# A change to a kernel

A Trainium2 kernel in raw Bass. Each change is traced through the code before it is run; then its result is given, and at the end why.

## The inputs

The reference program's inputs, by name, type and shape:

~~~text
L0_attn_x: float32 [8, 512, 128]
L0_attn_norm_w: float32 [128]
L0_attn_in_proj_w: float32 [772, 128]
L0_attn_conv_w: float32 [256, 1, 4]
L0_attn_conv_b: float32 [256]
L0_attn_A_log: float32 [4]
L0_attn_D: float32 [4]
L0_attn_dt_bias: float32 [4]
L0_attn_out_proj_w: float32 [128, 256]
L0_ffn_Wg: float32 [8, 128]
L0_ffn_W1: float32 [8, 512, 128]
L0_ffn_b1: float32 [8, 512]
L0_ffn_Wo: float32 [128, 256]
L0_ffn_bo: float32 [128]
L1_attn_ln_w: float32 [128]
L1_attn_ln_b: float32 [128]
L1_attn_Wh: float32 [128, 512]
L1_attn_bh: float32 [512]
L1_attn_Wqk: float32 [128, 128]
L1_attn_bqk: float32 [128]
L1_attn_qk_w: float32 [4, 128]
L1_attn_qk_b: float32 [4, 128]
L1_attn_rel_table: float32 [32]
L1_attn_Wout: float32 [256, 128]
L1_attn_bout: float32 [128]
L1_ffn_w_gate: int32 [384, 128]
L1_ffn_w_up: int32 [384, 128]
L1_ffn_w_down: int32 [128, 384]
~~~

## The kernel

This version passes the check below. Parts that the changes do not touch are left out, as marked.

~~~python
import concourse.bass as bass
from concourse import mybir
from contextlib import ExitStack
ALU = mybir.AluOpType
ACT = mybir.ActivationFunctionType
AX = mybir.AxisListType
F32 = mybir.dt.float32
F32R = mybir.dt.float32r
BF16 = mybir.dt.bfloat16
I32 = mybir.dt.int32
U32 = mybir.dt.uint32
P = 128
SEQS, TOK = 8, 512
CH = TOK // P
NT = SEQS * CH
HEADS, HD = 4, 64
INNER = HEADS * HD
EXPERTS, HID = 8, 256
GROUP = 32
FFN = 384
# ... lines 21 to 25 left out
GTILES = tuple(2 * n // P + EXPERTS - 1 for n in GCAP)
# ... lines 27 to 30 left out
AHEAD = 4
# ... lines 32 to 37 left out
def build(nc, x_in, vectors, rows, in_wT, W1T, b1, squares, W4, b4, Wff, out):
    ctx = ExitStack()
    with ctx:
        def sb(name, shape, dt=F32):
            return ctx.enter_context(nc.sbuf_tensor(name, shape, dt))
        def sem(name):
            return ctx.enter_context(nc.semaphore(name))
        X = sb("X", [P, SEQS, CH, P])
# ... lines 46 to 51 stand in the diff
        ident = sb("ident", [P, P])
        identb = sb("identb", [P, P], BF16)
        zero = sb("zero", [P, P])
        onesb = sb("onesb", [P, P], BF16)
        earlier = sb("earlier", [P, P], BF16)
# ... lines 57 to 79 left out
        alog, dtb, table = shared[:, 0:4], shared[:, 4:8], shared[0:GROUP, 8:40]
        bo_rows, bout_rows = shared[:, 40:168], shared[:, 168:296]
        out_weights = sb("out_weights", [P, 6, P])
        w_out, w_o, w_att = (out_weights[:, 2 * k:2 * k + 2] for k in range(3))
# ... lines 84 to 91 left out
        wff, wdn = wffn[:, 0:2 * FFN], wffn[:, 2 * FFN:].rearrange("p (m n) -> p m n", m=3)
# ... lines 93 to 96 left out
        add = sb("add", [P, CH, P])
        z_cols, near, before = w_in[:, 0:TOK], w_in[:, TOK:TOK + P], w_in[:, TOK + P:TOK + 2 * P]
# ... lines 99 to 108 left out
        offset = sb("offset", [P, SEQS, CH])
        wsquare = sb("wsquare", [P, SEQS, CH])
        rtemp = sb("rtemp", [P, 2, CH])
        means = sb("means", [P, 4, SEQS, CH])
# ... lines 113 to 124 left out
        both = sb("both", [P, SEQS, CH])
# ... lines 126 to 129 left out
        z1 = sb("z1", [P, CH, P])
        rstats_t = sb("rstats_t", [P, CH, 6])
# ... lines 132 to 139 left out
        def sb(name, shape, dt=F32):
            return early.enter_context(nc.sbuf_tensor(name, shape, dt))
# ... lines 142 to 174 left out
        def sb(name, shape, dt=F32):
            return ctx.enter_context(nc.sbuf_tensor(name, shape, dt))
        ZT_hi = [sb(f"ZT_hi{k}", [P, TOK], F32R) for k in range(2)]
        ZT_lo = [sb(f"ZT_lo{k}", [P, TOK], F32R) for k in range(2)]
        slot_zs = sb("slot_zs", [P, AHEAD, TOK])
        slot_z = [slot_zs[:, k].rearrange("p (c d) -> p c d", c=CH) for k in range(AHEAD)]
# ... lines 181 to 195 left out
        og = slot_zs[:, 0:2]
        sg = slot_g[:, 0:6].rearrange("p (m two) d -> p m (two d)", m=3)
        hf = [shared_buf[:, k * 3 * TOK:(k + 1) * 3 * TOK].rearrange("p (m t) -> p m t", m=3) for k in range(2)]
        last_add = slot_g[:, 6:8].rearrange("p a (b d) -> p (a b) d", b=2)
        x_loaded, w1_loaded, weights_loaded, rel_written, rel_loaded = (
            sem(n) for n in ("x_loaded", "w1_loaded", "weights_loaded", "rel_written", "rel_loaded"))
        consts, fillers = sem("consts"), sem("fillers")
        set_v, set_t, set_a, set_g = sem("set_v"), sem("set_t"), sem("set_a"), sem("set_g")
        parts_written, rows_moved, out_stored = sem("parts_written"), sem("rows_moved"), sem("out_stored")
        x_new, stats_made, mv_made, scale_made, z_made = (
            sem(n) for n in ("x_new", "stats_made", "mv_made", "scale_made", "z_made"))
        zT_made, hi_made, lo_made = sem("zT_made"), sem("hi_made"), sem("lo_made")
        pool_step = sem("pool_step")
        resB_made, resB_tile, resC_made, rstats_made, rmv_made = (
            sem(n) for n in ("resB_made", "resB_tile", "resC_made", "rstats_made", "rmv_made"))
        fold_made, folded, w1hi_made, w1lo_made, dt_made = (
            sem(n) for n in ("fold_made", "folded", "w1hi_made", "w1lo_made", "dt_made"))
        step_v, step_a = sem("step_v"), sem("step_a")
        expA_made, cum_in_psum, cum_copied, parts_made, partsT_in_psum, shifted_made, wlo_made, resD_made = (
# ... lines 215 to 220 stand in the diff
            sem("A_" + n) for n in ("proj", "tap", "conv", "bc", "th", "xc", "tz", "gz"))
        G_made, T_made, D_made, E_made, M_made, dtx_made, btok_made, wdtx_made = (
            sem("A_" + n) for n in ("G", "T", "D", "E", "M", "dtx", "btok", "wdtx"))
        Y_made, y1_made, y_made, S_made, sd_made, st_made, YT_made, yf_made, yg_made, out_made = (
            sem("A_" + n) for n in ("Y", "y1", "y", "S", "sd", "st", "YT", "yf", "yg", "out"))
        logits_made, lg_read, gate_v, gate_a, pick_made, rank_made, rk_read, dest_made, z_cols_made, below_made, z_cols_T = (
            sem("G_" + n) for n in ("logits", "lg", "gate_v", "gate_a", "pick", "rank", "rk", "dest", "z_cols", "below", "z_cols_T"))
        table_v, table_made, back_made, cleared = sem("table_v"), sem("table_made"), sem("back_made"), [sem(f"cleared{g}") for g in range(2)]
        scattered = [sem(f"scattered{k}") for k in range(4)]
        slot_loaded = [sem(f"slot_loaded{k}") for k in range(AHEAD)]
        slot_stored = [sem(f"slot_stored{k}") for k in range(4)]
        zvar_made, zpow_made, rvar_made, rpow_made, ln_step = (
            sem(n) for n in ("zvar", "zpow", "rvar", "rpow", "ln_step"))
        slotT_made, slot_hi, slot_lo, h_made, tanh_made, g_made = (
            sem("S_" + n) for n in ("slotT", "hi", "lo", "h", "tanh", "g"))
        gathered = [sem(f"gathered{k}") for k in range(CH)]
        acc_made, accT_in_psum, accT_made, moe_made = (sem("B_" + n) for n in ("acc", "accTp", "accT", "moe"))
        cproj_made, cact_made, var_made, s1_made, s2_made, lkT_made, lkt_made, att_made = (
            sem("C_" + n) for n in ("proj", "act", "var", "s1", "s2", "lkT", "lkt", "att"))
        kv_made, kvs_made, o_made, og_made, cout_made, cz_made, czb_made = (
            sem("C_" + n) for n in ("kv", "kvs", "o", "og", "out", "cz", "czb"))
        gu_made, sg_made, hf_made, dn_made = (
            sem("D_" + n) for n in ("gu", "sg", "hf", "dn"))
        block = ctx.enter_context(nc.Block())
        def cols(c):
            return slice(c * P, (c + 1) * P)
        NEARLY, NLOADS = 4, 4
        DCREDIT = 3
# ... lines 249 to 263 left out
        QUADS = [(g, q) for g in range(2) for q in range((GTILES[g] + 3) // 4)]
        def quad_tiles(g, q):
            return range(4 * q, min(4 * q + 4, GTILES[g]))
        def quad_loads(n):
            return 16 * sum(len(quad_tiles(*QUADS[m])) for m in range(n % AHEAD, n + 1, AHEAD))
        def quad_end(n):
            g, q = QUADS[n]
            return GFIRST[g] + quad_tiles(g, q)[-1] + 1
# ... lines 272 to 285 left out
        def z_ring(stage, i):
            return {0: 0, 1: i % 4, 2: i % 2, 3: 0}[stage]
# ... lines 288 to 298 stand in the diff
        @block.sync
        def _(sp):
            def x_pair(j):
                sp.dma_start(X[:].rearrange("p (j two) c d -> p j (two c) d", two=2)[:, j],
                             x_pairs[j].rearrange("(c p) d -> p c d", p=P)).then_inc(x_loaded, 16)
            def w1_pair(j):
                sp.dma_start(w1.rearrange("p (j two) n -> p j two n", two=2)[:, j],
# ... lines 306 to 308 left out
            def next_x(j):
                sp.wait_ge(x_loaded, 16 * j)
                x_pair(j)
            def next_w1(j):
                sp.wait_ge(w1_loaded, 16 * j)
                w1_pair(j)
            x_pair(0)
            for dst, src in ((columns[:], vectors), (w_in[:], in_wT), (shared[:], rows.to_broadcast([P, 296])),
                             (b1r.rearrange("p e n -> p (e n)"), b1)):
                sp.dma_start(dst, src).then_inc(early_loaded, 16)
# ... lines 319 to 322 left out
            for dst, src in ((out_weights[:], squares.rearrange("k p n -> p k n")), (w4[:], W4), (b4r[:], b4),
                             (wffn_i, Wff)):
                sp.dma_start(dst, src).then_inc(weights_loaded, 16)
# ... lines 326 to 328 left out
            sp.wait_ge(fillers, 1)
            sp.wait_ge(parts_made, 6)
            sp.dma_start(parts_scratch.rearrange("(p q n) -> p q n", q=3, n=P), cpartsT).then_inc(parts_written, 16)
            sp.wait_ge(parts_written, 16)
            sp.dma_start(parts[0:3 * HEADS, :, :], parts_scratch.rearrange("(t r n) -> r t n", r=3 * HEADS, n=P))\
              .then_inc(rows_moved, 16)
            sp.wait_ge(shifted_made, 2 + len(set(BUCKETS[16:])))
            sp.dma_start(scratch.rearrange("(p n) -> p n", n=65), shifted[:]).then_inc(rel_written, 16)
            sp.wait_ge(rel_written, 16)
            sp.wait_ge(fillers, 1)
# ... lines 339 to 346 left out
            def rows_ready(g):
                sp.wait_ge(table_made, g + 1)
                sp.wait_ge(cleared[g], 16 * (GROWS[g] // CLEAR))
                for k in range(4):
                    sp.wait_ge(scattered[k], 2 * CH * 16 * (g + 1))
            def load_quad(n):
                g, q = QUADS[n]
                if n >= AHEAD:
                    sp.wait_ge(slotT_made, n - AHEAD + 1)
                tiles = quad_tiles(g, q)
# ... lines 357 to 359 left out
                for j, first in zip(tiles, firsts):
                    sp.dma_start(slot_z[n % AHEAD][:, j % 4],
                                 z_rows[g].rearrange("r d -> (r d)")[bass.ds(first, P * P)].rearrange("(p d) -> p d", d=P))\
                      .then_inc(slot_loaded[n % AHEAD], 16)
            def store_pair(g, j, many):
                r = ring(g, j)
                sp.wait_ge(g_made, GFIRST[g] + j + many)
                sp.dma_start(g_rows[g][j * P:(j + many) * P, :].rearrange("(k p) d -> p k d", p=P),
                             slot_g[:, r % 8:r % 8 + many]).then_inc(slot_stored[r // 2 % 4], 16)
            rows_ready(0)
            for n in range(AHEAD):
                load_quad(n)
            for n, (g, q) in enumerate(QUADS):
                for j in quad_tiles(g, q):
                    if j % 2 == 1 or j == GTILES[g] - 1:
                        store_pair(g, j - j % 2, 1 + j % 2)
                    if j == min(4 * q + 2, GTILES[g] - 1) and n + AHEAD < len(QUADS):
# ... lines 377 to 386 stand in the diff
            pool.memset(negavg, -1.0 / P).then_inc(set_g, 1)
# ... lines 388 to 392 left out
            pool.affine_select(out=ident[:], in_=ident[:], compare_op=ALU.not_equal, fill=1.0, base=0,
# ... lines 394 to 399 left out
            pool.tensor_copy(identb[:], ident[:]).then_inc(consts, 1)
            def scales(i, done):
                pool.wait_ge(mv_made, (i + 1) * CH)
                pool.wait_ge(scale_made, i)
                pool.wait_ge(xs_made, i)
                m, v = mv[:, :, 0], mv[:, :, 1]
                pool.tensor_scalar(negmean[:], m, -1.0, None, ALU.mult).then_inc(pool_step, 1)
                pool.tensor_scalar(vars_t[:, 0], v, LN_EPS, None, ALU.add).then_inc(pool_step, 1)
                pool.tensor_scalar(vars_t[:, 1], v, 1.0 + RMS_EPS, LN_EPS * RMS_EPS, ALU.mult, ALU.add)\
                    .then_inc(pool_step, 1)
                pool.wait_ge(pool_step, done + 3)
                pool.wait_ge(z_made, i * CH)
                pool.tensor_tensor(rstds[:], vars_t[:], mhalf[:], ALU.pow).then_inc(pool_step, 1)
                pool.wait_ge(pool_step, done + 4)
                pool.tensor_tensor(shift[:], negmean[:], rstds[:, 1], ALU.mult).then_inc(scale_made, 1)
                pool.tensor_copy(x_rstd[:, i, :], rstds[:, 0]).then_inc(xs_made, 1)
                return done + 4
# ... lines 417 to 422 left out
            def res_power(stage, i):
                pool.wait_ge(rvar_made, RES_AT[stage, i] + 1)
                pool.tensor_tensor(rtemp[:, 0] if stage == 2 else res_rstd[:, i], rvar[:], mhalf[:, 0], ALU.pow)\
                    .then_inc(rpow_made, 1)
# ... lines 427 to 580 left out
            def lastD(i):
                pool.wait_ge(ladd_made, (i + 1) * CH)
                pool.tensor_tensor(X[:, i], X[:, i], last_add, ALU.add).then_inc(x_final, 1)
# ... lines 584 to 595 left out
        def _(act):
# ... lines 597 to 601 left out
            def z(stage, i, tiles=range(CH)):
                n = stage * SEQS + i
                if tiles[0] == 0:
                    act.wait_ge(scale_made, n + 1)
                    if stage == 1:
                        act.wait_ge(zT_made, SEQS)
                        if i > 3:
                            act.wait_ge(z_cols_T, i - 3)
                            act.wait_ge(scattered[i % 4], 2 * CH * 16)
                    elif stage == 2 and i < 2:
                        act.wait_ge(z_cols_T, SEQS)
                        act.wait_ge(scattered[i], 2 * CH * 16 * 2)
                    else:
                        act.wait_ge(zT_made, HI_AT[stage] + (i - 1 if stage == 2 else i))
                dst = Zr[z_ring(stage, i)]
                k = 1 if stage in (0, 2) else 0
                for c in tiles:
                    act.activation(dst[:, c], X[:, i, c], ACT.Identity, bias=shift[:, c:c + 1],
                                   scale=rstds[:, k, c:c + 1]).then_inc(z_made, 1)
            def input_z(i, c, made):
                act.activation(z1[:, c], X[:, i, c], ACT.Identity, bias=x_shift[:, i, c:c + 1],
                               scale=x_rstd[:, i, c:c + 1]).then_inc(made, 1)
# ... lines 624 to 657 left out
            act.activation(sm[:, 2], sm[:, 1], ACT.Exp, scale=-1.0).then_inc(step_a, 1)
            def tapA(i, half):
                act.wait_ge(proj_made, i * 6 + half + 1)
                act.wait_ge(xc_made, i * 2)
                act.activation(u[:, half], bank(half), ACT.Identity, bias=convb[:, half:half + 1],
                               scale=convw[:, half, 3:4]).then_inc(tap_made, 1)
                if half == 1:
                    act.wait_ge(conv2_made, i * 3)
                    for k in range(1, 4):
                        act.activation(taps[k - 1], bank(1), ACT.Identity,
                                       scale=convw[:, 1, 3 - k:4 - k]).then_inc(taps_made, 1)
# ... lines 669 to 682 left out
            def bcA(i, n, par):
# ... lines 684 to 689 left out
                act.activation((Bf, Cf[par])[n][:], bank(n), ACT.Copy).then_inc(bc_made, 1)
            def tzA(i, half, par, free):
                act.wait_ge(proj_made, i * 6 + 5 + half)
# ... lines 693 to 698 stand in the diff
                    if i * 3 + c > 1:
                        act.wait_ge(S_made, i * 3 + c - 1)
                    act.activation(Btok[:, (i * 3 + c) % 2], bank(3)[:, INNER:INNER + P], ACT.Copy).then_inc(btok_made, 1)
                act.wait_ge(D_made, i * CH + c + 1)
                act.wait_ge(Y_made, i * CH + max(c - 1, 0))
                act.activation(Edec[:, c % 2].rearrange("p h i -> p (h i)"), bank(4), ACT.Exp).then_inc(E_made, 1)
            def stepA(i, c, par, first=False, last=False):
# ... lines 706 to 710 left out
                if c == 0:
# ... lines 712 to 714 left out
                    act.activation(ytok[:, 0], bank(6)[:, 0:INNER], ACT.Copy).then_inc(y_made, 1)
                    act.wait_ge(S_made, i * 3 + 1)
                    act.activation(St, bank(7)[:, 0:INNER], ACT.Copy).then_inc(st_made, 1)
# ... lines 718 to 740 left out
            for n, (h, w) in enumerate(((wff_hi, wff), (w4_hi, w4s))):
                act.wait_ge(set_v, (7, 9)[n])
                act.activation(h[:], w[:], ACT.Copy).then_inc(set_a, 1)
# ... lines 744 to 746 left out
            def slot_halves(n):
                act.wait_ge(slotT_made, n + 1)
                if n > 1:
                    act.wait_ge(h_made, quad_end(n - 2))
                act.activation(ZT_hi[n % 2][:], bank(4), ACT.Copy).then_inc(slot_hi, 1)
            def slot_tanh(n):
                act.wait_ge(h_made, n + 1)
                if n >= 4:
                    act.wait_ge(g_made, n - 3)
                act.activation(half_tanh[:, n % 4], bank(H_BANKS[n % 4])[:, HID:2 * HID], ACT.Tanh, scale=0.5).then_inc(tanh_made, 1)
# ... lines 757 to 766 left out
            for n, (g, q) in enumerate(QUADS):
                for j in quad_tiles(g, q):
                    if j == 4:
                        weights_exp(g)
                    if g == 0 and 0 < j and j % 2 == 0 and NT + j // 2 - 1 < GATE_END:
                        gate(NT + j // 2 - 1, 0)
                    slot_tanh(GFIRST[g] + j)
                    if j % 4 == 1 and n + 1 < len(QUADS):
                        slot_halves(n + 1)
                    if g == 1 and j - 2 in MOE_AT:
                        accT_copy(MOE_AT.index(j - 2), 6)
# ... lines 778 to 784 stand in the diff
                    act.wait_ge(var_made, i * 4)
                    act.activation(qkf[:], bank(2), ACT.Silu).then_inc(cact_made, 1)
                elif n in (1, 4):
                    k = 1 if n == 1 else 0
                    if not isinstance(i, int) or i > 0:
                        act.wait_ge(o_made, (i - 1) * 2)
                    act.activation(vt[par][:, 2 * k:2 * k + 2, :], bank(3 + k).rearrange("p (c n) -> p c n", c=2),
                                   ACT.Silu).then_inc(cact_made, 1)
                else:
                    if not isinstance(i, int) or i > 0:
                        act.wait_ge(og_made, (i - 1) * 2)
                    act.activation(gt[par][:, n - 2], bank(n - 2), ACT.Silu).then_inc(cact_made, 1)
            def kvC(i, c):
                act.wait_ge(kv_made, i * 3 + c + 1)
                act.wait_ge(o_made, i * 2)
                act.activation(kvs[:, c], bank(3)[:, 0:HID], ACT.Copy, scale=1.0 / GROUP).then_inc(kvs_made, 1)
            def siluD(i, m):
                act.wait_ge(gu_made, i * 3 + m + 1)
                act.wait_ge(hf_made, i * 3 + m + 1)
                act.activation(sg[:, m], bank(GATE_BANKS[m]), ACT.Silu, scale=1.0 / 127).then_inc(sg_made, 1)
            def stageC(i, par, last=False):
# ... lines 806 to 809 left out
                act.activation(lkt[:].rearrange("p c d -> p (c d)"), bank(2), ACT.Copy).then_inc(lkt_made, 1)
# ... lines 811 to 830 left out
                if not last:
                    siluC(i + 1, 1 - par, 3)
                act.wait_ge(resC_made, i)
                for c in range(CH):
                    input_z(i, c, cz_made)
                if not last:
                    siluC(i + 1, 1 - par, 1)
                    siluC(i + 1, 1 - par, 4)
                j = i + 2
# ... lines 840 to 846 stand in the diff
            def residD(i):
# ... lines 848 to 857 stand in the diff
                    residD(i - 1)
            stageD(0, 0, first=2)
            stageD(1, 1, first=1)
            for i in range(2, SEQS - 3, 2):
                stageD(i, 0)
# ... lines 863 to 869 stand in the diff
            def ln_op(ins):
                steps_ln[0] += 1
                ins.then_inc(ln_step, 1)
            def stats(stage, i):
                bn_stats(stage, i)
                bn_aggr(stage, i)
            def scales(stage, i):
                n = stage * SEQS + i
                dve.wait_ge(zpow_made, n - SEQS + 1)
                dve.wait_ge(z_made, n * CH)
                k = 1 if stage == 2 else 0
                if stage == 3:
                    dve.scalar_tensor_tensor(shift[:], mv[:, :, 0], -1.0, rstds[:, k], ALU.mult, ALU.mult)\
                       .then_inc(scale_made, 1)
                else:
                    ln_op(dve.scalar_tensor_tensor(prod[:], mv[:, :, 0], -1.0, rstds[:, k], ALU.mult, ALU.mult))
                    dve.wait_ge(ln_step, steps_ln[0])
                    dve.tensor_scalar(shift[:], prod[:], 1.0, None, ALU.add).then_inc(scale_made, 1)
                if stage == 2:
                    dve.tensor_copy(x_rstd[:, i], rstds[:, 0]).then_inc(xs_made, 1)
                    dve.scalar_tensor_tensor(x_shift[:, i], mv[:, :, 0], -1.0, rstds[:, 0], ALU.mult, ALU.mult)\
                       .then_inc(xs_made, 1)
            def bn_stats(stage, i):
                n = stage * SEQS + i
                dve.wait_ge(mv_made, n * CH)
                if stage > 0:
                    dve.wait_ge(x_new, n - SEQS + 1)
                for c in range(CH):
                    dve.bn_stats(stats_t[:, c], X[:, i, c]).then_inc(stats_made, 1)
# ... lines 899 to 911 left out
            def x_add(stage, i):
                n = RES_AT[stage, i]
                dve.wait_ge(rpow_made, n + 1)
                if stage == 2:
                    ln_op(dve.tensor_tensor(res_rstd[:, i], rtemp[:, 0], weight[:, i], ALU.mult))
                    dve.wait_ge(ln_step, steps_ln[0])
                for c in range(CH):
                    ins = dve.scalar_tensor_tensor(X[:, i, c], RES[:, i, c], res_rstd[:, i, c:c + 1], X[:, i, c],
                                                   ALU.mult, ALU.add)
                ins.then_inc(x_new, 1)
                constant(stage, i)
# ... lines 923 to 932 left out
            def lo(stage, i, dst, src):
                dve.wait_ge(hi_made, HI_AT[stage] + i + 1)
                dve.tensor_tensor(dst, bank(5), src.bitcast(F32), ALU.subtract).then_inc(lo_made, 1)
            def rstats(stage, i):
                rbn_stats(stage, i)
                rbn_aggr(stage, i)
# ... lines 939 to 951 left out
            def rbn_aggr(stage, i):
                n = RES_AT[stage, i]
                dve.wait_ge(rstats_made, (n + 1) * CH)
                dve.wait_ge(rpow_made, n)
                for c in range(CH):
                    dve.bn_aggr(rmv[:, c], rstats_t[:, c]).then_inc(rmv_made, 1)
                dve.wait_ge(rmv_made, (n + 1) * CH)
                ln_op(dve.tensor_copy(means[:, stage - 1, i], rmv[:, :, 0]))
                if stage == 2:
                    ln_op(dve.tensor_tensor(wsquare[:, i], weight[:, i], weight[:, i], ALU.mult))
                    dve.wait_ge(ln_step, steps_ln[0])
                    ln_op(dve.tensor_tensor(wsquare[:, i], wsquare[:, i], rmv[:, :, 1], ALU.mult))
                    dve.wait_ge(ln_step, steps_ln[0])
                    dve.tensor_scalar(rvar[:], wsquare[:, i], LN_EPS, None, ALU.add).then_inc(rvar_made, 1)
                else:
                    dve.tensor_scalar(rvar[:], rmv[:, :, 1], LN_EPS, None, ALU.add).then_inc(rvar_made, 1)
# ... lines 968 to 1034 left out
            def slot_table(g, part):
# ... lines 1036 to 1039 left out
                left, right = z1[:].rearrange("p c d -> p (c d)"), add[:].rearrange("p c d -> p (c d)")
# ... lines 1041 to 1227 left out
            def decayed(i, c):
                dve.wait_ge(E_made, i * CH + c + 1)
                dve.wait_ge(G_made, i + 1)
                dve.tensor_tensor(Mdec[:, c % 2], Edec[:, c % 2],
                                  bank(5)[:, cols(c)].unsqueeze(1).to_broadcast([P, HEADS, P]), ALU.mult)\
                   .then_inc(M_made, 1)
            def residA(t, i, c):
                dve.wait_ge(out_made, t + 1)
                dve.wait_ge(YT_made, min(t + 2, NT))
                dve.wait_ge(xs_made, i + 1)
                dve.scalar_tensor_tensor(RES[:, i, c], X[:, i, c], x_rstd[:, i, c:c + 1], bank(2)[:, 2 * P:3 * P],
                                         ALU.mult, ALU.add).then_inc(resA_made, 1)
            def yfA(t, c, par, ring):
                dve.wait_ge(YT_made, t + 1)
                if ring:
                    dve.wait_ge(out_made, t - 1)
# ... lines 1244 to 1249 stand in the diff
                    chunk_in(i, c + 1)
                    decayed(i, c + 1)
# ... lines 1252 to 1261 left out
                    dve.wait_ge(y1_made, i * 3 + c)
                    dve.tensor_tensor(ytok[:, c % 2], ytok[:, c % 2], bank(6)[:, 0:INNER], ALU.add).then_inc(y_made, 1)
# ... lines 1264 to 1269 stand in the diff
                if not (first and c == 0):
                    yfA(t - 1, (c + 3) % CH, par if c > 0 else 1 - par, not (first and c < 3))
# ... lines 1272 to 1293 left out
            decayed(0, 0)
            dve.wait_ge(consts, 13)
# ... lines 1296 to 1306 stand in the diff
                if r > 7:
                    dve.wait_ge(slot_stored[r // 2 % 4], 16 * (r // 8))
                dve.scalar_tensor_tensor(slot_g[:, r % 8], half_tanh[:, n % 4], 1.0, bank(H_BANKS[n % 4])[:, 0:HID],
# ... lines 1310 to 1317 left out
            def residB_tile(t):
                i, c = divmod(t, CH)
                dve.wait_ge(moe_made, t + 1)
                ins = dve.scalar_tensor_tensor(RES[:, i, c], bo_rows[:], both[:, i, c:c + 1], bank(MOE_BANKS[t % 2])[:, 0:P],
                                               ALU.mult, ALU.add)
                ins.then_inc(resB_tile, 1)
            def residB(i, b):
                dve.wait_ge(moe_made, (i + 1) * CH)
                for c in range(CH):
# ... lines 1327 to 1333 stand in the diff
            residA(NT - 1, SEQS - 1, CH - 1)
            for n, (g, q) in enumerate(QUADS):
                for j in quad_tiles(g, q):
                    if g == 0 and 0 < j and NT + j // 2 - 1 < GATE_END:
                        if j % 2 == 0:
                            gate(NT + j // 2 - 1, 0)
                            gate(NT + j // 2 - 1, 1)
                        elif j > 2:
                            gate(NT + j // 2 - 1, 2)
# ... lines 1343 to 1348 left out
                    if j % 4 == 1 and n + 1 < len(QUADS):
                        slot_rest(n + 1)
# ... lines 1351 to 1353 left out
                        residB_tile(MOE_AT.index(j - 5))
                    if g == 1 and j in (26, 34):
# ... lines 1356 to 1374 stand in the diff
                    dve.wait_ge(o_made, (i - 1) * 2)
                for k in (2, 0, 3, 1):
                    dve.tensor_scalar(qv[par][:, k], qkf[:], qkw[:, k:k + 1], qkb[:, k:k + 1], ALU.mult, ALU.add)\
                       .then_inc(var_made, 1)
# ... lines 1379 to 1385 stand in the diff
                dve.scalar_tensor_tensor(hf[par][:, m], bank(UP_BANKS[m]), 1.0 / (127 * 127), sg[:, m],
                                         ALU.mult, ALU.mult).then_inc(hf_made, 1)
            def stageC(i, par, last=False):
# ... lines 1389 to 1423 left out
                if last:
                    for m in range(EARLY_D):
                        gatedD(0, m, 0)
                for half in range(2):
# ... lines 1428 to 1430 left out
                    dve.tensor_tensor(og[:, half], bank(6 + half), gt[par][:, half], ALU.mult).then_inc(og_made, 1)
                    if half == 0 and moe:
                        rbn_aggr(2, i + 3)
                if i > 0:
                    rstats(3, i - 1)
# ... lines 1436 to 1444 stand in the diff
            rstats(3, SEQS - 1)
            scales(3, 2)
            def lastD(i):
                dve.wait_ge(rpow_made, 3 * SEQS + i + 1)
                constant(4, i)
                dve.wait_ge(ln_step, steps_ln[0])
                dve.wait_ge(x_final, i)
                for c in range(CH):
                    dve.tensor_scalar(last_add[:, c], RES[:, i, c], res_rstd[:, i, c:c + 1], res_shift[:, i, c:c + 1],
                                      ALU.mult, ALU.add).then_inc(ladd_made, 1)
            def stageD(i, par, first=0, last=0):
                for m in range(3):
                    if m == 0 and first < 2 and last < 1:
# ... lines 1458 to 1464 stand in the diff
                if first < 2 and last < 2:
                    lo(3, i + 1, ZT_lo[1 - par][:], ZT_hi[1 - par][:])
                if first < 2 and last < 1:
                    scales(3, i + 2)
                if first < 1:
                    lastD(i - 2)
                if first < 2:
# ... lines 1472 to 1483 stand in the diff
                (lh, ll), (rh, rl) = lhs, rhs
# ... lines 1485 to 1491 left out
            def zT(stage, i, free=None, value=0):
                pe.wait_ge(z_made, (stage * SEQS + i + 1) * CH)
                pe.wait_ge(lo_made, HI_AT[stage] + i)
# ... lines 1495 to 1499 left out
            def gate(step, place):
                for i, at in gate_at(step):
                    if place == at - 7 and at in (8, 9):
                        if step < NT:
                            pe.wait_ge(yf_made, 2 * (step - 1))
                        else:
                            pe.wait_ge(resA_made, NT)
# ... lines 1507 to 1588 left out
            def chunk_in(i, c, par):
# ... lines 1590 to 1599 left out
                pe.wait_ge(E_made, t)
# ... lines 1601 to 1621 left out
            def yT_A(t, c):
                pe.wait_ge(y_made, t + 1)
                pe.wait_ge(yf_made, 2 * t)
# ... lines 1625 to 1635 stand in the diff
                    ins = pe.matmul(bank(6)[:, h * HD:(h + 1) * HD], Mdec[:, c % 2, h],
                                    dtx[:, c % 2, h * HD:(h + 1) * HD], start=True, stop=True)
                if c > 0:
                    pe.wait_ge(st_made, i * 3 + c)
                    ins = pe.matmul(bank(6)[:, INNER:2 * INNER], Cf[par][:, cols(c)], St, start=True, stop=True)
# ... lines 1641 to 1666 left out
            pe.wait_ge(lo_made, 1)
# ... lines 1668 to 1675 left out
            pe.wait_ge(lo_made, SEQS)
# ... lines 1677 to 1687 left out
            pe.wait_ge(set_v, 10)
            pe.wait_ge(consts, 13)
# ... lines 1690 to 1705 stand in the diff
                elif n == 2:
                    pe.wait_ge(dtx_made, NT)
                    pe.wait_ge(btok_made, 3 * SEQS)
                elif n == 3:
                    pe.wait_ge(M_made, NT)
# ... lines 1711 to 1714 left out
                if j % 4 == 0:
                    pe.wait_ge(slot_lo, quad + 1)
                whole = (w1_hi[:].rearrange("p e n -> p (e n)"), w1_lo[:].rearrange("p e n -> p (e n)"))
                split3(bank(H_BANKS[n % 4]), zt(quad % 2, j % 4), [w[:, bass.ds(expert, 512)] for w in whole]).then_inc(h_made, 1)
# ... lines 1719 to 1725 left out
            def moe_out(t, b):
                pe.wait_ge(accT_made, t + 1)
                if t == 0:
                    pe.wait_ge(resA_made, NT)
# ... lines 1730 to 1733 left out
                    resB_done(pe, t // CH - 1)
                at = 0 if t < 3 * CH else t % CH
# ... lines 1736 to 1742 stand in the diff
                    pe.wait_ge(table_made, g + 1)
                _, experts = nc.values_load_multi_w_load_instructions(
                    tile_expert[0:1, g, tiles[0]:tiles[0] + len(tiles)], engines=[mybir.EngineType.PE], min_val=0,
                    max_val=512 * (EXPERTS - 1), skip_runtime_bounds_check_because=IN_RANGE)
                for j in tiles:
                    if g == 0 and 0 < j and NT + j // 2 - 1 < GATE_END:
                        if j % 2 == 0:
                            gate(NT + j // 2 - 1, 0)
                            gate(NT + j // 2 - 1, 1)
                        elif j > 2:
                            gate(NT + j // 2 - 1, 2)
# ... lines 1754 to 1757 left out
                    if g == 0 and j == 1:
                        pe.wait_ge(resA_made, NT - 1)
# ... lines 1760 to 1768 left out
            def projC(i, par, n):
                pe.wait_ge(lo_made, 1 + (SEQS + i))
# ... lines 1771 to 1774 left out
                    ins = split3(bank(2), w4p(512, 640), zt(par))
                elif n in (1, 4):
                    pe.wait_ge(cact_made, i * 5)
                    if n == 1 and i > 0:
# ... lines 1779 to 1784 stand in the diff
                else:
                    pe.wait_ge(cact_made, i * 5)
                    if i > 0:
                        pe.wait_ge(accT_made, min(i + 2, SEQS - 1) * CH + n + 1)
                    ins = split3(bank(n - 2), w4p(HID + P * (n - 2), HID + P * (n - 1)), zt(par))
                ins.then_inc(cproj_made, 1)
            def kvC(i, par, c):
                if c > 0:
                    pe.wait_ge(kvs_made, i * 3 + c)
                pe.matmul(bank(3)[:, 0:HID], lkt[:, c], vt[par][:, c], start=c == 0, stop=True, skip_group_check=True)\
# ... lines 1795 to 1804 stand in the diff
                pe.wait_ge(hf_made, i * 3 + m + 1)
# ... lines 1806 to 1808 left out
            def stageC(i, par, last=False):
# ... lines 1810 to 1841 left out
                if last:
                    pe.wait_ge(lo_made, 2 * SEQS + 1)
# ... lines 1844 to 1879 left out
            def down(i, par, tiles):
                if tiles[0] == 0:
                    pe.wait_ge(hf_made, (i + 1) * 3 + DCREDIT)
                    pe.wait_ge(resD_made, i)
                for c in tiles:
                    for m in range(3):
                        ins = pe.matmul(bank(7)[:, cols(c)], hf[par][:, m, cols(c)], wdn[:, m], start=m == 0, stop=m == 2)
                if tiles[-1] == CH - 1:
                    ins.then_inc(dn_made, 1)
            def stageD(i, par, first=0, last=0):
                pe.wait_ge(lo_made, 2 * SEQS + i + 1)
# ... lines 1891 to 1902 stand in the diff
                stageD(i, 0)
# ... lines 1904 to 1910 stand in the diff
           L1_attn_ln_b, L1_attn_Wh, L1_attn_bh, L1_attn_Wqk, L1_attn_bqk, L1_attn_qk_w, L1_attn_qk_b,
# ... lines 1912 to 1946 left out
~~~

## The check

Each version is built for the chip and then run in the instruction-level simulator with its race detector on. The run must end, and the outputs must be finite and agree with the reference within bounds. A version can fail by a data race, a semaphore race, a deadlock, NaN or inf, wrong values, a read of memory that it has not written, or a refusal by the build. The simulator fills memory that was never written with NaN and refuses most reads of bytes that still belong to an earlier tile.

## Change 1, to the kernel above

~~~diff
--- before.py
+++ after.py
@@ -46,6 +46,7 @@
         RES = sb("RES", [P, SEQS, CH, P])
         res_shift = sb("res_shift", [P, SEQS, CH])
         res_rstd = sb("res_rstd", [P, SEQS, CH])
+        one_act = sb("one_act", [1, 1])
         ps = ctx.enter_context(nc.psum_tensor("ps", [P, 8, 512], F32))
         def bank(b):
             return ps[:, b, :]
@@ -215,6 +216,7 @@
             sem(n) for n in ("expA_made", "cum_in_psum", "cum_copied", "parts_made", "partsT_in_psum", "shifted_made",
                              "wlo_made", "resD_made"))
         xs_made, ladd_made, x_final = sem("xs_made"), sem("ladd_made"), sem("x_final")
+        last_shift, ladd_act = sem("last_shift"), sem("ladd_act")
         taps_made, conv2_made = sem("A_taps"), sem("A_conv2")
         early_loaded, resA_made = sem("early_loaded"), sem("resA_made")
         proj_made, tap_made, conv_made, bc_made, th_made, xc_made, tz_made, gz_made = (
@@ -288,11 +290,12 @@
         SCATTER_AT = {14: ((0, 0),), 15: ((0, 1),), 16: ((0, 2),), 18: ((0, 3), (1, 0)), 19: ((1, 1),), 20: ((1, 2),),
                       22: ((1, 3), (2, 0)), 23: ((2, 1),), 24: ((2, 2),), 26: ((2, 3), (3, 0)), 27: ((3, 1),),
                       28: ((3, 2), (3, 3)), 30: ((4, 0),), 31: ((4, 1),), 32: ((4, 2), (4, 3)),
-                      34: ((5, 0), (5, 1)), 35: ((5, 2), (5, 3)), 38: ((6, 0), (6, 1)), 39: ((6, 2), (6, 3)),
+                      34: ((5, 0), (5, 1)), 36: ((5, 2), (5, 3)), 38: ((6, 0), (6, 1)), 39: ((6, 2), (6, 3)),
                       42: ((7, 0), (7, 1)), 43: ((7, 2), (7, 3))}
         GATE_END = CH * SEQS + 13
         H_BANKS = (0, 1, 3, 5)
         MOE_BANKS = (2, 7)
+        OUT_BANKS = [5, 5, 5, 5, 4, 4, 5, 5]
         GATE_BANKS, UP_BANKS = (0, 4, 3), (1, 2, 6)
         EARLY_D = 2
         MOE_AT = (14, 16, 18, 20, 22, 24, 26, 28, 30, 32, 33, 34)
@@ -377,10 +380,14 @@
                         if QUADS[n + AHEAD] == (1, 0):
                             rows_ready(1)
                         load_quad(n + AHEAD)
-            for i in range(0, SEQS):
+            for i in range(SEQS - 1):
                 sp.wait_ge(x_final, i + 1)
                 sp.dma_start(out[i].rearrange("(c p) d -> p c d", p=P), X[:, i]).then_inc(out_stored, 16)
-            sp.wait_ge(out_stored, 16 * SEQS)
+            for n, c in enumerate((2, 0)):
+                sp.wait_ge(x_final, SEQS + n)
+                sp.dma_start(out[SEQS - 1, c * P:(c + 2) * P].rearrange("(c p) d -> p c d", p=P), X[:, SEQS - 1, c:c + 2])\
+                  .then_inc(out_stored, 16)
+            sp.wait_ge(out_stored, 16 * (SEQS + 1))
         @block.gpsimd
         def _(pool):
             pool.memset(ident[:], 0.0).then_inc(set_g, 1)
@@ -693,6 +700,8 @@
                 if free is not None:
                     act.wait_ge(yg_made, free)
                 act.activation(gz[par][:, half], bank(half), ACT.Tanh, scale=0.5).then_inc(tz_made, 1)
+            def set_of(function):
+                act.activation(one_act[:], alog[0:1, 0:1], function)
             def decayA(i, c):
                 if c < CH - 1:
                     act.wait_ge(T_made, i * CH + c + 1)
@@ -778,7 +787,7 @@
                     if g == 1 and j == 34:
                         z(2, 0)
             hi(2, 0, ZT_hi[0][:], h_made, quad_end(len(QUADS) - 2))
-            z(2, 1)
+            set_of(ACT.Silu)
             def siluC(i, par, n):
                 act.wait_ge(cproj_made, i * 5 + PROJ_AT[n] + 1)
                 if n == 0:
@@ -840,7 +849,9 @@
                 z(2 + j // SEQS, j % SEQS)
                 if last:
                     hi(3, 1, ZT_hi[1][:], cproj_made, 5 * SEQS)
-            for n in (0, 2, 3, 1, 4):
+            siluC(0, 0, 0)
+            z(2, 1)
+            for n in (2, 3, 1, 4):
                 siluC(0, 0, n)
             for i in range(SEQS):
                 stageC(i, i % 2, last=i == SEQS - 1)
@@ -848,10 +859,12 @@
                 act.wait_ge(dn_made, i + 1)
                 act.activation(RES[:, i].rearrange("p c d -> p (c d)"), bank(7), ACT.Copy).then_inc(resD_made, 1)
             def stageD(i, par, first=0, last=0):
-                if first < 2 and last < 2:
+                if first < 1 and last < 2:
                     z(3, i + 1)
                 for m in range(EARLY_D if first == 2 else 0, 3):
                     siluD(i, m)
+                    if first == 1 and m == 0:
+                        z(3, i + 1)
                 if first < 2 and last < 2:
                     hi(3, i + 1, ZT_hi[1 - par][:], gu_made, i * 3)
                 if first < 2:
@@ -863,7 +876,14 @@
                 stageD(i + 1, 1)
             stageD(SEQS - 2, 0, last=1)
             stageD(SEQS - 1, 1, last=2)
-            residD(SEQS - 1)
+            for half in range(2):
+                act.wait_ge(dn_made, SEQS + half)
+                act.activation(RES[:, SEQS - 1, 2 * half:2 * half + 2], bank(5 + half)[:, 0:HID].rearrange("p (c d) -> p c d", c=2),
+                               ACT.Copy).then_inc(resD_made, 1)
+            act.wait_ge(last_shift, 1)
+            for c in range(2):
+                act.activation(last_add[:, c], RES[:, SEQS - 1, c], ACT.Identity, bias=res_shift[:, SEQS - 1, c:c + 1],
+                               scale=res_rstd[:, SEQS - 1, c:c + 1]).then_inc(ladd_act, 1)
         @block.vector
         def _(dve):
             steps_ln = [0]
@@ -1244,6 +1264,11 @@
                 for half in range(2):
                     dve.scalar_tensor_tensor(yf[:, c % 2, half], xc[par][:, half, cols(c)], dskip[:, half:half + 1],
                                              bank(2)[:, cols(half)], ALU.mult, ALU.add).then_inc(yf_made, 1)
+            def slot_rest(n):
+                dve.wait_ge(slot_hi, n + 1)
+                if n > 1:
+                    dve.wait_ge(h_made, quad_end(n - 2))
+                dve.tensor_tensor(ZT_lo[n % 2][:], bank(4), ZT_hi[n % 2][:].bitcast(F32), ALU.subtract).then_inc(slot_lo, 1)
             def stepA(i, c, par, first=False, last=False):
                 t = i * CH + c
                 if c < CH - 1:
@@ -1264,6 +1289,8 @@
                 if c == CH - 1 and not last:
                     chunk_in(i + 1, 0)
                     decayed(i + 1, 0)
+                if t == NT - 1:
+                    slot_rest(0)
                 gate(t, 1)
                 if not (first and c < 2):
                     residA(t - 2, i if c >= 2 else i - 1, (c + 2) % CH)
@@ -1296,11 +1323,6 @@
             stageA(0, 0, first=True)
             for i in range(1, SEQS):
                 stageA(i, i % 2, last=i == SEQS - 1)
-            def slot_rest(n):
-                dve.wait_ge(slot_hi, n + 1)
-                if n > 1:
-                    dve.wait_ge(h_made, quad_end(n - 2))
-                dve.tensor_tensor(ZT_lo[n % 2][:], bank(4), ZT_hi[n % 2][:].bitcast(F32), ALU.subtract).then_inc(slot_lo, 1)
             def slot_gate(n):
                 dve.wait_ge(tanh_made, n + 1)
                 r = ring(0, n) if n < GTILES[0] else ring(1, n - GTILES[0])
@@ -1327,7 +1349,6 @@
                     ins = dve.scalar_tensor_tensor(RES[:, i, c], bo_rows[:], both[:, i, c:c + 1], bank(b)[:, cols(c)],
                                                    ALU.mult, ALU.add)
                 ins.then_inc(resB_made, 1)
-            slot_rest(0)
             residA(NT - 2, SEQS - 1, CH - 2)
             yfA(NT - 1, CH - 1, 1, True)
             slot_gate(0)
@@ -1356,19 +1377,18 @@
                         rbn_stats(2, (j - 26) // 8)
                     if g == 1 and j in (27, 35):
                         rbn_aggr(2, (j - 27) // 8)
-                    if g == 1 and j in (29, 37):
-                        x_add(2, (j - 29) // 8)
-                    if g == 1 and j in (30, 38):
-                        bn_stats(2, (j - 30) // 8)
+                    if g == 1 and j in (30, 37):
+                        x_add(2, (j - 30) // 7)
                     if g == 1 and j == 31:
+                        bn_stats(2, 0)
+                    if g == 1 and j == 32:
                         bn_aggr(2, 0)
-                    if g == 1 and j == 32:
+                    if g == 1 and j == 33:
                         scales(2, 0)
+            lo(2, 0, ZT_lo[0][:], ZT_hi[0][:])
+            bn_stats(2, 1)
             residB_tile(3 * CH - 1)
-            lo(2, 0, ZT_lo[0][:], ZT_hi[0][:])
             bn_aggr(2, 1)
-            scales(2, 1)
-            rstats(2, 2)
             def variants(i, par):
                 dve.wait_ge(cact_made, i * 5 + 1)
                 if not isinstance(i, int) or i > 0:
@@ -1379,7 +1399,7 @@
             def residC(i):
                 dve.wait_ge(czb_made, i + 1)
                 dve.wait_ge(cout_made, i + 1)
-                dve.tensor_tensor(RES[:, i], z1[:], bank(5).rearrange("p (c d) -> p c d", c=CH), ALU.add)\
+                dve.tensor_tensor(RES[:, i], z1[:], bank(OUT_BANKS[i]).rearrange("p (c d) -> p c d", c=CH), ALU.add)\
                    .then_inc(resC_made, 1)
             def gatedD(i, m, par):
                 dve.wait_ge(sg_made, i * 3 + m + 1)
@@ -1436,9 +1456,12 @@
                 if last:
                     lo(3, 1, ZT_lo[1][:], ZT_hi[1][:])
             variants(0, 0)
+            scales(2, 1)
+            rstats(2, 2)
             dve.wait_ge(fillers, 7)
             for i in range(SEQS):
                 stageC(i, i % 2, last=i == SEQS - 1)
+            gatedD(0, EARLY_D, 0)
             x_add(3, 2)
             stats(3, 2)
             residC(SEQS - 1)
@@ -1458,7 +1481,7 @@
                         x_add(3, i + 2)
                     if first < 1:
                         dve.wait_ge(dn_made, i - 1)
-                    if first < 2 or m >= EARLY_D:
+                    if first < 2:
                         gatedD(i, m, par)
                     if m == 0 and first < 2 and last < 1:
                         stats(3, i + 2)
@@ -1472,12 +1495,28 @@
                     rstats(4, i - 1)
             for i in range(SEQS):
                 stageD(i, i % 2, first=max(2 - i, 0), last=max(i - SEQS + 3, 0) if i > SEQS - 3 else 0)
-            rstats(4, SEQS - 1)
-            lastD(SEQS - 2)
-            lastD(SEQS - 1)
-            dve.wait_ge(ladd_made, SEQS * CH)
-            dve.wait_ge(x_final, SEQS - 1)
-            dve.tensor_tensor(X[:, SEQS - 1], X[:, SEQS - 1], last_add, ALU.add).then_inc(x_final, 1)
+            i = SEQS - 1
+            dve.wait_ge(rmv_made, 4 * SEQS * CH - CH)
+            for half in range(2):
+                dve.wait_ge(resD_made, SEQS + half)
+                for c in (2 * half, 2 * half + 1):
+                    dve.bn_stats(rstats_t[:, c], RES[:, i, c]).then_inc(rstats_made, 1)
+                if half == 0:
+                    lastD(SEQS - 2)
+            rbn_aggr(4, i)
+            dve.wait_ge(rpow_made, 4 * SEQS)
+            ln_op(dve.scalar_tensor_tensor(rtemp[:, 1], means[:, 3, i], -1.0, res_rstd[:, i], ALU.mult, ALU.mult))
+            dve.wait_ge(ln_step, steps_ln[0])
+            dve.tensor_tensor(res_shift[:, i], offset[:, i], rtemp[:, 1], ALU.add).then_inc(last_shift, 1)
+            dve.wait_ge(last_shift, 1)
+            dve.wait_ge(x_final, i)
+            for c in (2, 3):
+                dve.tensor_scalar(last_add[:, c], RES[:, i, c], res_rstd[:, i, c:c + 1], res_shift[:, i, c:c + 1],
+                                  ALU.mult, ALU.add).then_inc(ladd_made, 1)
+            dve.wait_ge(ladd_made, i * CH + 2)
+            dve.tensor_tensor(X[:, i, 2:4], X[:, i, 2:4], last_add[:, 2:4], ALU.add).then_inc(x_final, 1)
+            dve.wait_ge(ladd_act, 2)
+            dve.tensor_tensor(X[:, i, 0:2], X[:, i, 0:2], last_add[:, 0:2], ALU.add).then_inc(x_final, 1)
         @block.tensor
         def _(pe):
             def split3(dst, lhs, rhs, start=True, stop=True):
@@ -1625,11 +1664,23 @@
                 for half in range(2):
                     ins = pe.transpose(bank(2)[:, cols(half)], ytok[:, c % 2, cols(half)], ident[:])
                 ins.then_inc(YT_made, 1)
+            def slot_T(n):
+                g, q = QUADS[n]
+                pe.wait_ge(slot_loaded[n % AHEAD], quad_loads(n))
+                pe.wait_ge(slot_lo, n)
+                if n == 0:
+                    pe.wait_ge(E_made, NT)
+                tiles = quad_tiles(g, q)
+                for j in tiles:
+                    ins = pe.transpose(bank(4)[:, cols(j % 4)], slot_z[n % AHEAD][:, j % 4], ident[:])
+                ins.then_inc(slotT_made, 1)
             def stepA(i, c, par, first=False, last=False):
                 t = i * CH + c
                 if c < CH - 1:
                     chunk_in(i, c + 1, par)
                 gate(t, 0)
+                if t == NT - 1:
+                    slot_T(0)
                 pe.wait_ge(M_made, t + 1)
                 pe.wait_ge(y_made, t)
                 for h in range(HEADS):
@@ -1690,16 +1741,6 @@
             stageA(0, 0, first=True)
             for i in range(1, SEQS):
                 stageA(i, i % 2, last=i == SEQS - 1)
-            def slot_T(n):
-                g, q = QUADS[n]
-                pe.wait_ge(slot_loaded[n % AHEAD], quad_loads(n))
-                pe.wait_ge(slot_lo, n)
-                if n == 0:
-                    pe.wait_ge(E_made, NT)
-                tiles = quad_tiles(g, q)
-                for j in tiles:
-                    ins = pe.transpose(bank(4)[:, cols(j % 4)], slot_z[n % AHEAD][:, j % 4], ident[:])
-                ins.then_inc(slotT_made, 1)
             def slot_h(n, quad, j, expert):
                 if n == 0:
                     pe.wait_ge(gz_made, 2 * SEQS)
@@ -1736,7 +1777,6 @@
                 for h in range(2):
                     ins = pe.matmul(bank(b)[:, cols(at)], accT[:, t % 2, h], w_o[:, h], start=h == 0, stop=h == 1)
                 ins.then_inc(moe_made, 1)
-            slot_T(0)
             for n, (g, q) in enumerate(QUADS):
                 tiles = quad_tiles(g, q)
                 if q == 0:
@@ -1779,6 +1819,8 @@
                         resB_done(pe, min(i + 2, SEQS - 1))
                     if n == 4:
                         pe.wait_ge(kvs_made, i * 3)
+                        if i > 1 and OUT_BANKS[i - 2] == 4:
+                            pe.wait_ge(resC_made, i - 1)
                     k = 1 if n == 1 else 0
                     for c in range(2):
                         ins = split3(bank(3 + k)[:, c * HID:(c + 1) * HID], zt(par, 2 * k + c), w4p(0, HID))
@@ -1795,10 +1837,11 @@
                   .then_inc(kv_made, 1)
             def outC(i, left):
                 pe.wait_ge(og_made, i * 2 + 2)
-                pe.wait_ge(lo_made, left)
+                if OUT_BANKS[i] == 5:
+                    pe.wait_ge(lo_made, left)
                 for c in range(CH):
                     for half in range(2):
-                        ins = pe.matmul(bank(5)[:, cols(c)], og[:, half, cols(c)], w_att[:, half],
+                        ins = pe.matmul(bank(OUT_BANKS[i])[:, cols(c)], og[:, half, cols(c)], w_att[:, half],
                                         start=half == 0, stop=half == 1)
                 ins.then_inc(cout_made, 1)
             def gate_up(i, m, par):
@@ -1891,12 +1934,10 @@
                 if first < 2:
                     for m in range(3):
                         gate_up(i, m, par)
-                if first < 2:
-                    down(i - 1, 1 - par, (0, 1))
                 if first < 2 and last < 2:
                     zT(3, i + 1, resC_made, SEQS)
                 if first < 2:
-                    down(i - 1, 1 - par, (2, 3))
+                    down(i - 1, 1 - par, range(CH))
             stageD(0, 0, first=2)
             stageD(1, 1, first=1)
             for i in range(2, SEQS - 3, 2):
@@ -1904,7 +1945,12 @@
                 stageD(i + 1, 1)
             stageD(SEQS - 2, 0, last=1)
             stageD(SEQS - 1, 1, last=2)
-            down(SEQS - 1, 1, range(CH))
+            pe.wait_ge(hf_made, SEQS * 3 + DCREDIT)
+            for c in range(CH):
+                for m in range(3):
+                    ins = pe.matmul(bank(5 + c // 2)[:, cols(c % 2)], hf[1][:, m, cols(c)], wdn[:, m], start=m == 0, stop=m == 2)
+                if c % 2 == 1:
+                    ins.then_inc(dn_made, 1)
 _INS = ["x", "vectors", "rows", "in_wT", "W1T", "b1", "squares", "W4", "b4", "Wff"]
 def kernel(L0_attn_x, L0_attn_norm_w, L0_attn_in_proj_w, L0_attn_conv_w, L0_attn_conv_b, L0_attn_A_log, L0_attn_D,
            L0_attn_dt_bias, L0_attn_out_proj_w, L0_ffn_Wg, L0_ffn_W1, L0_ffn_b1, L0_ffn_Wo, L0_ffn_bo, L1_attn_ln_w,
~~~

### Trace

**Step 1. Hunks in order.**
- `one_act` [1,1]; semaphores `last_shift`, `ladd_act`.
- `SCATTER_AT` key 35 becomes 36. New `OUT_BANKS`: bank 4 for i = 4, 5, else bank 5.
- SP: sequence 7 is stored in two halves, chunks 2:4 then 0:2.
- ACT: `set_of(ACT.Silu)`; `z(2, 1)` moves behind `siluC(0, 0, 0)`; `z(3, 2)` moves inside stage D 1; the tail drains banks 5 and 6 and writes `last_add[:, 0:2]`.
- DVE: `slot_rest(0)` moves to t = 31; slot-loop places shift; `scales(2, 1)` and `rstats(2, 2)` follow `variants(0, 0)`; `gatedD(0, 2)` goes earlier; new tail.
- PE: `slot_T(0)` moves to t = 31; a wait is added in `projC`; `outC` uses `OUT_BANKS`; `down` is merged; the last `down` is split over banks 5 and 6.

**Step 2. `set_of`.** It reads `alog[0:1, 0:1]`, part of the `shared` tile loaded at the start and long used by ACT's era. It writes one word that nobody reads. Operands are SBUF float32 at matching shape; legal. `one_act` itself is 4 bytes in a partition.

**Step 3. `slot_T(0)` at t = 31.** Does bank 4 still hold the decay sums? `pe.wait_ge(E_made, NT)` requires all 32 exponentials to have read it. ACT's 32nd waits `Y_made` 28 + 2 = 30, which PE has issued by t = 29, so no cycle lies there. `slot_loaded` needs `rows_ready(0)`: scatters of sequences 0 to 3, the last at key 28, before step 31. The key moved to 36 concerns sequence 5, so group 0 does not depend on it.

DVE's `slot_rest(0)` now stands before `gate(31, 1)` and waits for `slot_hi` 1. ACT's call of `slot_halves(0)` and ACT's gate waits are left out, so a cycle there is not shown.

**Step 4. Stage 2 start.** DVE runs `variants(0, 0)` before `scales(2, 1)`; variants need `cact_made` 1. ACT issues `siluC(0, 0, 0)` before `z(2, 1)`, which waits `scale_made` 18. The two printed orders agree. PE's place for `zT(2, 1)` is left out. `x_add` at `(30, 37)` with `(j - 30) // 7` gives sequences 0 and 1. `bn_stats`, `bn_aggr` and `scales` for sequence 0 follow at 31, 32, 33; ACT's `z(2, 0)` comes after its tanh of j = 34, so DVE at 33 can be fed.

**Step 5. `outC` on bank 4.** For i = 4 it writes bank 4 and drops the `lo_made` wait, which guarded bank 5 only. Who else uses bank 4? In `projC`, `k = 1 if n == 1 else 0` with `bank(3 + k)`: n = 1 writes bank 4 and n = 4 writes bank 3.

The new wait, `if i > 1 and OUT_BANKS[i - 2] == 4: pe.wait_ge(resC_made, i - 1)`, sits inside `if n == 4`. For i = 6 it waits for `residC(4)` before bank 3 is written, whereas the bank 4 writer is n = 1. ACT takes n = 1 before n = 4, which suggests PE does too; `PROJ_AT` is left out.

Could another wait cover n = 1? It has `cact_made` 30 and `resB_done`, and neither names `residC(4)`. The wait `lo_made` 15 may cover it through a `zT` that waits on `resC_made`, but those calls are left out. This stays a strong but unproved suspicion.

**Step 6. Stage D order.** ACT at i = 1 runs `siluD(1, 0)` first, needing `gu_made` 4 and `hf_made` 4. PE issues the three `gate_up(1, m)` before `zT(3, 2)`. With `DCREDIT` 3, `gate_up(1, 0..2)` need `hf_made` 4 to 6, met by `gatedD(0, 0..2)`. DVE's early `gatedD(0, 2)` needs `siluD(0, 2)`, which ACT issues at the start of stage D 0, behind stage C only. That order closes on the printed engines. The merged `down` keeps `hf_made` and `resD_made` because its range starts at 0.

**Step 7. Last `down`.** `hf_made` 24 + 3 = 27 shows all gated products done, so bank 6 (`UP_BANKS[2]`) has been read. Bank 5 was last read by `lo(3, 7)`, covered by `lo_made` 24 in `stageD(7)`. Dropping `resD_made` is harmless since bank 7 is not written. `dn_made` goes 7, 8, 9, and ACT waits 8 then 9. Each half is 256 columns, matching `RES[:, 7, 2h:2h+2]`. `resD_made` goes 8, 9 and DVE waits those.

**Step 8. Final statistics.** `rmv_made` 124 frees `rstats_t` after the aggregation of sequence 6. `rbn_aggr` waits `rstats_made` 128. `means[:, 3, 7]` is copied before the `rvar` instruction; the DVE queue is strict FIFO, and `rpow_made` 32 depends on that later instruction's completion through Pool. The `rtemp` read is closed by the `ln_step` wait. ACT's read of `RES` written by itself is covered because `last_shift` depends on `resD_made` 9.

**Step 9. `last_add`.** `lastD(6)` on DVE fills all four chunks; Pool then runs `X[:, 6] + last_add` and raises `x_final` to 7. DVE's new writes of chunks 2 and 3 follow `dve.wait_ge(x_final, i)`, i = 7: ordered.

ACT's writes of chunks 0 and 1 follow only `act.wait_ge(last_shift, 1)`. `last_shift` comes after `rpow_made` 32 and two DVE operations, and precedes the `x_final` wait on DVE. So is Pool's read of chunks 0 and 1 finished? Only if Pool issues `lastD(6)` before `res_power(4, 7)`. Pool's loop is left out, but the earlier DVE tail ran `rstats(4, SEQS - 1)` and then `lastD(SEQS - 2)`, so Pool serving them in that order is natural. Pool then raises `rpow_made` 32 and starts the 512-element add, while DVE's two small operations release ACT to overwrite the addends. Per the Trainium skill's architecture overview, engines run in parallel and only semaphores order them; no printed wait orders this write after that read.

**Step 10. Output.** DVE waits `ladd_made` 30 = 28 + 2 and `ladd_act` 2. `x_final` 8 releases chunks 2:4 and 9 releases 0:2, matching SP's `(2, 0)`. Stores total seven plus two, matching `16 * (SEQS + 1)`.

**Step 11. Weighing.** Counts, shapes and banks of the tail close. Two accesses lack a printed order: bank 4 between `outC(4)` or `outC(5)` and the following n = 1 projection, whose guard sits on the bank 3 branch, and ACT's early write of `last_add[:, 0:2]` against Pool's read. The first would be met earlier. Both depend partly on unseen order, and both would be data races. A hidden cycle around the moved slot work is less likely. The forecast is a data race, with a fair chance that unseen queue order covers both.

Verdict before the run: it fails with a data race (chance of passing: 42 in 100).

### Result

The version failed with a data race.

~~~text
PsumBankConflict: PSUM bank conflict (core 0): PE WRITE(ps) and the earlier DVE READ(ps) both use PSUM bank 4, partitions 0-31, and nothing orders them: the earlier instruction is DVE instruction #1335 and engine PE is only synchronized with DVE instructions through #1317.
Prior Instruction I-5891 : DVE TensorTensor wait:S[C_out]>=5 out=[dt.float32@RES_set+2048:[[4096, 128], [1, 512]]] in=[dt.float32@z1_set:[[512, 128], [1, 512]], dt.float32@ps_set+2048:[[4096, 128], [1, 512]]] op=AluOpType.add  update:S[resC_made]++1
Current Instruction I-10083 :  PE Matmult wait:S[resB_made]>=5 out=[dt.float32@ps_set+2048:[[4096, 128], [1, 256]]] in=[dt.float32r@w4_hi_set:[[640, 128], [1, 256]], dt.float32r@ZT_hi0_set+256:[[512, 128], [1, 128]]] start_tensor_calc=True stop_tensor_calc=False tile_size=(128, 128) tile_position=(0, 0) 
~~~

## Trying a fix

Step 5 found this: PE's `projC(6, 0, 1)` writes bank 4 while `residC(4)`, DVE #1335, reads it; PE knows DVE only through #1317. The `resC_made` wait belongs to n = 1. Step 9's unordered `last_add` overwrite lacks its guard likewise; both are mended.

~~~diff
--- before.py
+++ after.py
@@ -882,4 +882,5 @@
                                ACT.Copy).then_inc(resD_made, 1)
             act.wait_ge(last_shift, 1)
+            act.wait_ge(x_final, SEQS - 1)
             for c in range(2):
                 act.activation(last_add[:, c], RES[:, SEQS - 1, c], ACT.Identity, bias=res_shift[:, SEQS - 1, c:c + 1],
@@ -1820,6 +1821,6 @@
                     if n == 4:
                         pe.wait_ge(kvs_made, i * 3)
-                        if i > 1 and OUT_BANKS[i - 2] == 4:
-                            pe.wait_ge(resC_made, i - 1)
+                    elif i > 1 and OUT_BANKS[i - 2] == 4:
+                        pe.wait_ge(resC_made, i - 1)
                     k = 1 if n == 1 else 0
                     for c in range(2):
~~~

Projections 6 and 7 now wait for `resC_made` 5 and 6 before writing bank 4. The message lists `residC(4)` as earlier, so a new cycle is unlikely. ACT waits for `x_final` 7, which needs only `lastD(6)`, not ACT's own addends; DVE's later increments follow the counted ones. The main risk is a fault hidden in stage D or the new tail, which this run may not have reached. Chance of passing: 80 in 100.

The patched version passed the check.

The run confirms that the two hunks together pass; the patched version was not run on a chip. The wait under n = 1 cures the bank 4 race. The `x_final` hunk was not tested alone, and "unordered" rests on Pool's left-out loop. DVE's own `x_final` wait, moved ahead of its `last_shift` increment, would also order ACT's writes after Pool's read.

## Why change 1 failed

The deciding rule comes from the message: a PE write and a DVE read of one PSUM bank and partitions need an order between them. The Trainium skill's PSUM page backs it: two engines on one bank and quadrant collide, giving an error status and wrong data. On hardware the result could be wrong when the two overlap (not run). In the passing kernel `residC` read bank 5, so the n = 1 projection never met it.

The trace in hindsight. The forecast of a data race was right. Step 5 decided it, and its recounted numbers hold. It left open whether `lo_made` 15 covers the read; the message settles that no wait did. Its order of n = 1 before n = 4 rested on the ACT order, with `PROJ_AT` left out. Step 9's doubt rested on Pool's left-out loop. The failing run does not show that race, and the patched version adds a wait there, so its pass does not tell whether the race was real. Step 3's moved slot work brought no reported cycle, and the patched version passed with it in place.

To carry over. When a result is moved to another PSUM bank, list every later writer of that bank and check that the writing engine is ordered after the reader of the old result before it writes, by a wait on the writer's own branch or by an earlier one. A wait on a sibling branch that is issued later does not protect it.
